# A change to a kernel

A Trainium2 kernel in raw Bass. Each change is traced through the code before it is run; then its result is given, and at the end why.

## The inputs

From the reference program:

~~~python
kernel_name = 'mk_decoder_preln_d1_seqx_r4_af5c03'
~~~

The reference program's inputs, by name, type and shape:

~~~text
x: float32 [8, 256, 512]
ctx_2048: float32 [8, 256, 512]
L0_attn_Wq: float32 [512, 512]
L0_attn_Wkv: float32 [512, 512]
L0_attn_Wo: float32 [512, 512]
L0_attn_bo: float32 [512]
L0_xattn_ssm_kernel: float32 [32, 512]
L0_xattn_D: float32 [32]
L0_ffn_gate_w: float32 [64, 512]
L0_ffn_e_bias: float32 [64]
L0_ffn_w1: float32 [64, 256, 512]
L0_ffn_w2: float32 [64, 512, 256]
L0_ffn_shared_up_w: float32 [1024, 512]
L0_ffn_shared_down_w: float32 [512, 1024]
~~~

## The kernel

This version passes the check below. Parts that the changes do not touch are left out, as marked.

~~~python
import numpy as np
from contextlib import ExitStack
import concourse.bass as bass
from concourse import mybir
P = 128
B, S, D = 8, 256, 512
T = B * S
NT = T // P
DC = D // P
H, KVH, HD = 16, 8, 32
NEG = -1e9
WIN, GLOB = 128, 64
# ... lines 13 to 17 left out
E, K, NG, TKG, CAP, I = 64, 6, 8, 4, 128, 256
SHD = 1024
# ... lines 20 to 22 left out
ODD, EVEN = list(range(1, NT, 2)), list(range(0, NT, 2))
# ... lines 24 to 26 left out
class Fills:
    def __init__(self, before, names, times=1):
        self.before, self.at, per = list(before), {}, [0] * NBANK
        for name, bank in names:
# ... lines 31 to 34 left out
        self.after = [a + times * b for a, b in zip(before, per)]
    def bank(self, name):
        return self.at[name][0]
    def free(self, name, i=0):
        bank, n = self.at[name]
# ... lines 40 to 44 left out
    def filled(self, name, i=0):
        bank, n = self.at[name]
        return (self.before[bank] + n + 1) + i * self.per[bank]
def program(nc, a, out):
    f32, u32 = mybir.dt.float32, mybir.dt.uint32
    ALU, ACT, AX = mybir.AluOpType, mybir.ActivationFunctionType, mybir.AxisListType
    V, G, A, TE = nc.vector, nc.gpsimd, nc.scalar, nc.tensor
# ... lines 52 to 55 left out
    with ctx:
        def sb(name, shape, dt=f32):
# ... lines 58 to 60 left out
        X = sb("residual", [P, NT, D])
        QT2 = sb("features_T", [P, DC, T])
        x3T = QT2
        ident = sb("ident", [P, P])
# ... lines 65 to 84 left out
        def carve(shape, at=None, rows=P):
            n = int(np.prod(shape))
            if at is not None:
                place[0] = at
            v = arena[0:rows, place[0]:place[0] + n]
            place[0] += n
            assert place[0] <= AREA, place[0]
            if len(shape) > 1:
                names = "abcde"[:len(shape)]
                v = v.rearrange(f"p ({' '.join(names)}) -> p {' '.join(names)}",
                                **{c: s for c, s in zip(names, shape)})
            return v
# ... lines 97 to 121 left out
        by_parity = X[:].rearrange("p (g k) d -> p g k d", g=2)
# ... lines 123 to 129 left out
        tring = carve([NTR, D], at=0)
        cring = carve([NTR, DC * B, 12])
        O2 = carve([DC, B, S])
        kvb = carve([NTR, DC * B, NPAIR], at=11904)
# ... lines 134 to 140 left out
        wfixed = carve([4, 2048], at=16896)
        suT = carve([DC, SHD])
        sdT = carve([SHD // P, D])
        gwT = carve([DC, E])
        ebias = carve([E])
        tri = carve([64])
        NX = 4
        W = carve([NT, E], at=9216)
        t1 = carve([NT, E])
        t2 = carve([NT, E])
        t3 = carve([NT, E])
        t4 = carve([NT, E])
        t5 = carve([NT, E])
        g1 = carve([NT, 8])
        g2 = carve([NT, 8])
        m8 = carve([NT, 8])
# ... lines 157 to 168 stand in the diff
        late = x3T.rearrange("p c (g b h t) -> p c g b h t", g=2, b=4, h=2)
        UE, NY = 8, 4
        GROUP = 2 * UE
        TILE_LINKS = {2: "first", 11: "late", GROUP - 1: "second"}
        xg = carve([UE, XW], at=8192)
        xgT = carve([2, DC, P])
        hrel = carve([2, 2, P])
# ... lines 176 to 178 left out
        htile = carve([SHD // P, 2 * P], at=0)
        tiles_out = X[:, 0:NT // 2, :].rearrange("p (g t) d -> p g t d", g=2)
        wlow = carve([2, 2048], at=2048)
        late_out = carve([4, D], at=6144)
        whigh = X[:, NT // 2:, :].rearrange("p (k t) d -> p k (t d)", k=2)
        wring = [wfixed[:, k, :] for k in range(4)] + [whigh[:, k, :] for k in range(2)] + [wlow[:, k, :] for k in range(2)]
        ps = ctx.enter_context(nc.psum_tensor("ps", [P, NBANK, 512], f32))
        full = [sem(f"bank{k}_filled") for k in range(NBANK)]
# ... lines 187 to 224 left out
        stats3_ready = sem("ln3_stats_ready")
        rstd3_ready = sem("ln3_rstd_ready")
        x3_ready = [sem(f"x3_slot{k}_ready") for k in range(NX)]
        x3_written = [sem(f"x3_slot{k}_written") for k in range(NX)]
        score_ready = sem("exp_logits_ready")
        sel_ready = sem("selection_ready")
# ... lines 231 to 233 left out
        idxf_ready = sem("slot_tokens_ready")
# ... lines 235 to 261 left out
        def pair_fills(i):
# ... lines 263 to 280 left out
            else:
                rot(("first", 0), ("first", 1))
            rot(*[("pv", 0, c) for c in range(2)])
            if not more:
                rot(("first", 2))
# ... lines 286 to 292 left out
            if not more:
                rot(("first", 3), ("end", "mid"), ("end", 1))
        for part in ("xT", "qk", "kqT"):
            prepared_fills(part)
        FA0 = Fills([0] * NBANK, names)
        FA = []
        for i in range(PAIRS):
            names = []
            pair_fills(i)
            FA.append(Fills(FA[-1].after if FA else FA0.after, names))
        FA1 = FA[-1]
# ... lines 304 to 310 stand in the diff
        for c in range(2):
            names += [(("up", c, j), j % 4) for j in range(SHD // P)]
        names += [(("dn", j), 4 + j) for j in range(4)]
        names += [(("idxT",), 0)]
        FS = Fills(FC.after, names)
        FE = Fills(FS.after, [(("xgT", s), s % 2) for s in range(UE)] + [(("h", s), 2 + s % 2) for s in range(UE)]
                   + [(("tile_up", k), 6) for k in range(2)] + [(("late",), 6)] + [(("tile_dn",), 7)],
                   E // UE)
        HEAD_LOOPS = SH // NTR - 4
        ASIDE = {19: ("o", 0), 20: ("o", 1), 21: ("o", 2), 22: ("o", 3),
                 28: ("x", 0), 29: ("x", 1), 30: ("x", 2), 31: ("x", 3)}
# ... lines 322 to 327 stand in the diff
        @block.sync
        def _(sp):
            for u in range(4):
                sp.dma_start(X[:, home(u), :], a["x"][u * P:(u + 1) * P, :]).then_inc(tile_loaded[u], 16)
            def load(dst, name, s):
                sp.dma_start(dst, a[name]).then_inc(s, 16)
            sp.wait_ge(tile_loaded[1], 16)
# ... lines 335 to 354 left out
            sp.dma_start(out[T:ROWS, :], zeros[:]).then_inc(zero_written, 16)
            sp.dma_start(xrows[T:ROWS, 0:D], zeros[:]).then_inc(zero_written, 16)
            sp.dma_start(xrows[T:ROWS, D:XW], zeros[:, 0:E]).then_inc(zero_written, 16)
            sp.wait_ge(pad_ready, 1)
            sp.dma_start(toep[:], kpad[:]).then_inc(toep_written, 16)
            sp.wait_ge(full[FA1.bank(("vmid",))], FA1.filled(("vmid",)))
# ... lines 361 to 370 left out
            for k, t in enumerate(ODD):
                sp.wait_ge(x3_ready[k % NX], k // NX + 1)
                sp.dma_start(xrows[t * P:(t + 1) * P, 0:D], x3[:, k % NX, :]).then_inc(x3_written[k % NX], 16)
            sp.wait_ge(gates_ready, 1)
            sp.dma_start(xrows[0:T, D:XW].rearrange("(t p) c -> p t c", p=P), W).then_inc(gates_written, 16)
            def load_expert(s, i):
                sp.dma_start(wring[s], a["wexp"][ds((i * UE + s) * P, P), :]).then_inc(wexp_loaded[s], 16)
            for k in range(NX):
                sp.wait_ge(x3_written[k], 16 * (NT // 2 // NX))
            for s in range(UE):
                if s == 4:
                    sp.wait_ge(upper_written, 16 * 2)
                if s == 6:
                    for first, last in ((0, 1), (2, 3)):
                        name = ("dn", last)
                        sp.wait_ge(empt[FS.bank(name)], FS.drained(name))
                        sp.dma_start(rows_by_parity(out[0:T, :])[:, 0, first:last + 1, :],
                                     X[:, first:last + 1, :]).then_inc(out_written, 16)
# ... lines 389 to 397 left out
        def _(pool):
# ... lines 399 to 450 left out
            def pair_products(s, i):
# ... lines 452 to 457 left out
                G.tensor_tensor(rows[:, :, :, 5:9], c[:, :, 0:4].unsqueeze(3).broadcast_to((P, M, 4, 4)),
                                c[:, :, 4:8].unsqueeze(2).broadcast_to((P, M, 4, 4)), ALU.mult)
                G.tensor_tensor(rows[:, :, :, 0:2], two[:, :, :, 0:1].broadcast_to((P, M, 4, 2)), two, ALU.mult)
                G.tensor_tensor(rows[:, :, :, 2], two[:, :, :, 1], two[:, :, :, 1], ALU.mult)
                for h in range(2):
                    ins = G.tensor_tensor(rows[:, :, 2 * h:2 * h + 2, 3:5],
                                          c[:, :, 4 * h:4 * h + 2].unsqueeze(3).broadcast_to((P, M, 2, 2)),
                                          c[:, :, 4 * h + 2:4 * h + 4].unsqueeze(2).broadcast_to((P, M, 2, 2)),
                                          ALU.mult)
# ... lines 467 to 477 left out
            def add_even(h):
                pool.wait_ge(aside_drained, aside_turn[h] + 1)
                for k in range(2):
                    at = home(2 * (2 * ASIDE[h][1] + k))
                    ins = G.tensor_tensor(X[:, at, :], X[:, at, :], oeven[:, k, :], ALU.add)
                ins.then_inc(even_added, 1)
            def rstd3(parity, n, first=0, end=NT // 2):
                pool.wait_ge(stats3_ready, n)
                r = rstd[:].rearrange("p (k g) -> p g k", g=2)[:, parity, first:end]
                G.tensor_tensor(r, r, minus_half[:, first:end], ALU.pow).then_inc(rstd3_ready, 1)
# ... lines 488 to 491 left out
            for h in range(HEAD_LOOPS * NTR, SH):
                if h + 2 < SH:
                    pair_products((h + 2) % NTR, (h + 2) // NTR)
                half_sums(h % NTR, h // NTR)
                if ASIDE.get(h + 1, " ")[0] == "o":
                    add_even(h + 1)
                if h == 24:
# ... lines 499 to 505 stand in the diff
            G.iota(slotno, [[1, P]], base=0, channel_multiplier=0, allow_small_or_imprecise_dtypes=True)
            G.drain()
            for k in range(4):
                G.iota(tile_rows[32 * k:32 * k + 32, 0:2], [[T // 8, 2]], base=32 + 64 * k, channel_multiplier=1,
                       allow_small_or_imprecise_dtypes=True)
            for k in range(4):
                G.iota(tile_rows[32 * k:32 * k + 32, 2:3], [[0, 1]], base=T // 8 + 64 * k, channel_multiplier=1,
                       allow_small_or_imprecise_dtypes=True)
            G.drain().then_inc(rev_ready, 1)
            def square(dst, src):
                G.tensor_tensor(dst, src, src, ALU.mult).then_inc(hid_ready, 1)
            for j in range(SHD // P):
                pool.wait_ge(empt[FS.bank(("up", 0, j))], FS.drained(("up", 0, j)))
                square(hid[:, j, :], hid[:, j, :])
            for j in range(SHD // P):
                pool.wait_ge(empt[FS.bank(("up", 1, j))], FS.drained(("up", 1, j)))
                if j < 4:
                    square(late[:, j, 0, :, 0, :], late[:, j, 0, :, 0, :])
# ... lines 524 to 530 stand in the diff
            G.drain()
            while width > 1:
                width //= 2
                G.tensor_tensor(t2[:, :, 0:width], t2[:, :, 0:width], t2[:, :, width:2 * width], ALU.add)
                G.drain()
            G.tensor_scalar(cnt, t2[:, :, 0], 1e-20, None, ALU.add)
            G.drain()
            G.tensor_tensor(cnt, cnt, minus_one[:], ALU.pow)
            G.drain()
            G.tensor_tensor(W, W, cnt.unsqueeze(2).broadcast_to((P, NT, E)), ALU.mult)
            G.drain()
            G.tensor_scalar(W, W, 2.5, None, ALU.mult).then_inc(gates_ready, 1)
            for k in range(NX):
                pool.wait_ge(x3_written[k], 16 * (NT // 2 // NX))
# ... lines 545 to 548 left out
            def gather(s):
                pool.indirect_dma_start(xg[:, s, :], None, xrows, bass.IndirectOffsetOnAxis(ap=idxg[:, s:s + 1], axis=0))\
                    .then_inc(xg_loaded[s], 16)
            def scatter(s, i, before):
# ... lines 553 to 556 left out
                pool.indirect_dma_start(out, bass.IndirectOffsetOnAxis(ap=idxs[:, s % NY:s % NY + 1], axis=0),
# ... lines 558 to 560 left out
                G.tensor_tensor(begun_mark[:], minus_half[:, 0:1], minus_half[:, 0:1], ALU.mult).then_inc(scatter_begun, 1)
            def scatter_tiles(which, before):
# ... lines 563 to 565 left out
                else:
                    g = ("first", "second").index(which)
# ... lines 568 to 598 left out
        def _(act):
            def load(dst, name, s):
                act.dma_start(dst, a[name]).then_inc(s, 16)
            def evacuate(fills, name, i, dst, src, scale=None):
                bank = fills.bank(name)
                act.wait_ge(full[bank], fills.filled(name, i))
                kw = {} if scale is None else {"scale": scale}
                A.activation(dst, src, ACT.Copy, **kw).then_inc(empt[bank], 1)
# ... lines 607 to 627 left out
            def gate_exps(i):
                act.wait_ge(asum_ready, i + 1)
                A.activation(edec, asum, ACT.Exp, scale=-1.0).then_inc(edec_ready, 1)
            def tokens_T(F, n):
                for u in range(4):
                    name = ("xT", u)
                    src = quad(F.bank(name))
                    if u == 2:
                        act.wait_ge(full[F.bank(name)], F.filled(name, n))
                        A.activation(xlnT[:, :, 1, 64:P], src[:, :, 0:64], ACT.Copy)
                        A.activation(xlnT[:, :, 1, 0:64], src[:, :, 64:P], ACT.Copy).then_inc(empt[F.bank(name)], 1)
                    else:
                        evacuate(F, name, n, xlnT[:, :, {0: 0, 1: 2, 3: 3}[u], :], src)
            def middle_v(F, n):
                bank = F.bank(("vmid",))
                act.wait_ge(full[bank], F.filled(("vmid",), n))
# ... lines 644 to 647 left out
            def qk_T(F, n):
                bank = F.bank(("kT", 0))
                act.wait_ge(full[bank], F.filled(("kT", 0), n))
# ... lines 651 to 690 left out
            load(ebias, "ebias", ffnw_loaded)
            load(tri, "tri", ffnw_loaded)
            A.drain()
            qv = QT2[:].rearrange("p l (b s) -> p (l b) s", b=B)
            def queries(s, i):
                h = i * NTR + s
                act.wait_ge(conv_used[s], i + 1)
                A.activation(qx[:, s, :, :], qv[:, :, ds(h * SD, SD)], ACT.Copy).then_inc(qx_ready, 1)
            def evacuate_even(h):
# ... lines 700 to 703 left out
                for k, bank in enumerate(aside_banks(h)):
                    t = 2 * (2 * n + k)
                    if what == "o":
                        ins = A.activation(oeven[:, k, :], ps[:, bank, :], ACT.Copy)
                    else:
                        ins = A.activation(x3T[:, :, t * P:(t + 1) * P], quad(bank), ACT.Copy)
# ... lines 710 to 724 left out
                    evacuate_even(h - 1)
            def hidden_out(c, j):
                bank = FS.bank(("up", c, j))
                act.wait_ge(full[bank], FS.filled(("up", c, j)))
                if c == 0:
                    dst, src = hid[:, j, :], ps[:, bank, :]
                else:
# ... lines 732 to 741 stand in the diff
            hidden_out(0, 0)
            for k, t in enumerate(ODD):
# ... lines 744 to 751 stand in the diff
            for c in range(2):
                for j in range(2 if c == 0 else 0, SHD // P):
                    hidden_out(c, j)
            with act.Fori(0, E // GROUP) as j:
                for r in range(GROUP):
                    s, i = r % UE, j * 2 + r // UE
                    evacuate(FE, ("xgT", s), i, xgT[:, s % 2, :, :], quad(FE.bank(("xgT", s))))
                    if r in (3, 5, 7, 9):
# ... lines 760 to 762 left out
                        act.wait_ge(full[6], FE.filled(("tile_up", q % 2), j * 2 + q // 2))
                        A.activation(htile[:, 2 * q:2 * q + 2, :].rearrange("p k t -> p (k t)"), ps[:, 6, :], ACT.Relu)\
                         .then_inc(empt[6], 1)
                    bank = FE.bank(("h", s))
                    act.wait_ge(full[bank], FE.filled(("h", s), i))
                    act.wait_ge(hsq_ready, i * UE + max(s, 1))
                    A.activation(hrel[:, s % 2, :, :].rearrange("p c t -> p (c t)"), ps[:, bank, 0:2 * P], ACT.Relu)\
                     .then_inc(empt[bank], 1)
        @block.vector
        def _(dve):
            def heads(v):
                return v.rearrange("p (h d) -> p h d", d=HD)
            def scores_out(F, n, b, c):
                for g in range(4 + 1):
                    if g < 4:
                        bank = F.bank(("s", b, c, g))
                        dve.wait_ge(full[bank], F.filled(("s", b, c, g), n))
                        V.scalar_tensor_tensor(prob[:, b, 4 * c + g, :, :],
# ... lines 781 to 783 left out
                                               op0=ALU.mult, op1=ALU.add).then_inc(empt[bank], 1)
                    if g:
                        dve.wait_ge(empt[F.bank(("s", b, c, g - 1))], F.drained(("s", b, c, g - 1), n))
                        V.tensor_reduce(negmax[:, b, 4 * c + g - 1, :], prob[:, b, 4 * c + g - 1, :, :],
                                        axis=AX.X, op=ALU.max, negate=True).then_inc(max_ready, 1)
            def probs_T(F, n, b, c):
                name = ("pT", b, c, 1)
                bank = F.bank(name)
                dve.wait_ge(full[bank], F.filled(name, n))
                V.tensor_copy(pT[:, 4 * c:4 * c + 4, 1, :], ps[:, bank, :].rearrange("p (g t) -> p g t", g=4))\
                 .then_inc(empt[bank], 1)
            def inverse_sums(b, c, i):
                dve.wait_ge(exp_ready, i * 16 + (2 * b + c + 1) * 4)
                V.reciprocal(rinv[:, b, 4 * c:4 * c + 4, :], rowsum[:, b, 4 * c:4 * c + 4, :]).then_inc(inverse_ready, 1)
            def attended(F, n, b, c=1):
                name = ("pv", b, c)
                bank = F.bank(name)
                dve.wait_ge(full[bank], F.filled(name, n))
# ... lines 802 to 812 left out
            def value_means(F, n):
                bank = F.bank(("vmean",))
                dve.wait_ge(full[bank], F.filled(("vmean",), n))
                V.tensor_scalar(vmean, ps[:, bank, 0:2 * B].rearrange("p (c b) -> p c b", c=2).unsqueeze(2)
                                .broadcast_to((P, 2, 4, B)), 1.0 / S, None, ALU.mult).then_inc(empt[bank], 1)
            def first_rows(F, n, j):
                bank = F.bank(("first", j))
                dve.wait_ge(bo_added, j + 1)
                dve.wait_ge(full[bank], F.filled(("first", j), n))
# ... lines 822 to 825 left out
            def first_stats(F, n, j):
                bank = F.bank(("first", j))
                dve.wait_ge(empt[bank], F.drained(("first", j), n))
# ... lines 829 to 832 left out
            def project(F, key, part, i):
# ... lines 834 to 836 left out
                dve.wait_ge(full[bank], F.filled((key, part)))
# ... lines 838 to 845 left out
            def ln2_stats(F, key, part, i):
                bank = F.bank((key, part))
                dve.wait_ge(empt[bank], F.drained((key, part)))
# ... lines 849 to 871 left out
            def gate_sums():
                V.drain()
                V.tensor_reduce(asum, xln, axis=AX.X, op=ALU.add, apply_absolute_value=True).then_inc(asum_ready, 1)
# ... lines 875 to 883 left out
            def upper_v(F, n):
                bank = F.bank(("vhi",))
                dve.wait_ge(full[bank], F.filled(("vhi",), n))
# ... lines 887 to 890 left out
            def rotate(F, n, m):
# ... lines 892 to 895 left out
                dve.wait_ge(full[bank], F.filled(("q", m), n))
# ... lines 897 to 905 left out
                dve.wait_ge(full[bank], F.filled(("k", m), n))
# ... lines 907 to 911 left out
            def upper_keys(F, n):
                for b in range(2):
                    name = ("kT", 1 + b)
                    bank = F.bank(name)
                    dve.wait_ge(full[bank], F.filled(name, n))
# ... lines 917 to 981 left out
            def ln2(t):
                V.tensor_scalar(xl2[:, t % 4, :], X[:, home(t), :], meanvar[:, t, 0:1], rstd[:, t:t + 1],
                                ALU.subtract, ALU.mult).then_inc(xl2_ready, 1)
            def ln2_variances(first, end):
# ... lines 986 to 989 left out
                V.tensor_scalar(rstd[:, first:end], meanvar[:, first:end, 1], EPS, None, ALU.add).then_inc(stats2_ready, 1)
# ... lines 991 to 1001 left out
            def features_T(t):
                bank = FQ.bank(("x2T", t))
                dve.wait_ge(full[bank], FQ.filled(("x2T", t)))
                V.tensor_copy(QT2[:, :, t * P:(t + 1) * P], ps[:, bank, :].rearrange("p (c t) -> p c t", c=4))\
                 .then_inc(empt[bank], 1)
            for t in range(2, NT):
                if t == NT - 4:
                    dve.wait_ge(rstd2_ready, 2)
                if t >= 4:
                    dve.wait_ge(full[FQ.bank(("x2T", t - 4))], FQ.filled(("x2T", t - 4)))
# ... lines 1012 to 1015 left out
            def head_products(s, i):
# ... lines 1017 to 1033 left out
                V.tensor_tensor(view(pr, 18, (32, 2 * M), (8, 2), (1, 2)), view(y, 3, (32, 2 * M), (1, 2), (16, 2)),
                                view(q, 0, (4, 2 * M), (0, 2), (1, 2)), ALU.mult).then_inc(conv_used[s], 1)
            def head_sums(s, i):
# ... lines 1037 to 1040 left out
                V.tensor_reduce(o[:, 2 * B:, :], halfsum[:, s % 2], axis=AX.X, op=ALU.add).then_inc(conv_done, 1)
# ... lines 1042 to 1083 left out
            def odd_sums(first, end):
                for k in range(first, end + 1):
                    if k < end:
                        t = ODD[k]
                        bank = FC.bank(("o", t))
                        dve.wait_ge(full[bank], FC.filled(("o", t)))
                        V.tensor_tensor(X[:, home(t), :], X[:, home(t), :], ps[:, bank, :], ALU.add).then_inc(empt[bank], 1)
                    if k > first:
                        before = ODD[k - 1]
                        dve.wait_ge(empt[FC.bank(("o", before))], FC.drained(("o", before)))
                        ln3_stats(before)
                ln3_variances(1, first, end)
            def odd_ln3(first, end):
                dve.wait_ge(rstd3_ready, 2 if first == 0 else 3)
                for k in range(first, end):
                    if k >= NX:
                        before = ("x3T", ODD[k - NX])
                        dve.wait_ge(full[FC.bank(before)], FC.filled(before))
                        dve.wait_ge(x3_written[k % NX], 16 * (k // NX))
                    ln3(x3[:, k % NX, :], ODD[k]).then_inc(x3_ready[k % NX], 1)
            odd_sums(0, NX)
            dve.wait_ge(aside_filled, 8)
            dve.wait_ge(x3e_written, 16 * (NT // 2))
            odd_ln3(0, NX)
            odd_sums(NX, NT // 2)
            odd_ln3(NX, NT // 2)
            dve.wait_ge(ffnw_loaded, 16 * 5)
            tile64 = (P, NT, E)
# ... lines 1112 to 1125 stand in the diff
            flat4 = t4.rearrange("p t e -> p (t e)")
            flat5 = t5.rearrange("p t e -> p (t e)")
            NP8 = NT * NG
            hi4 = flat3[:, 0:4 * NP8].rearrange("p (n e) -> p n e", e=4)
            lo4 = flat3[:, 4 * NP8:8 * NP8].rearrange("p (n e) -> p n e", e=4)
            V.tensor_tensor(hi4, v[:, :, 0:4], v[:, :, 4:8], ALU.max)
            V.tensor_tensor(lo4, v[:, :, 0:4], v[:, :, 4:8], ALU.min)
            V.drain()
            hi2, mn2, mx2, lo2 = (flat4[:, 2 * k * NP8:2 * (k + 1) * NP8].rearrange("p (n e) -> p n e", e=2)
# ... lines 1135 to 1141 left out
            hi1, mn1, mx1, lo1 = (flat5[:, k * NP8:(k + 1) * NP8].rearrange("p (n e) -> p n e", e=1) for k in range(4))
# ... lines 1143 to 1148 left out
            V.tensor_tensor(g1.rearrange("p t g -> p (t g)").unsqueeze(2), hi1, lo1, ALU.add)
            V.drain()
            gg = (P, NT, NG, NG)
            other = g1.unsqueeze(2).broadcast_to(gg)
            own = g1.unsqueeze(3).broadcast_to(gg)
            gt3 = t3.rearrange("p t (g h) -> p t g h", h=NG)
            eq4 = t4.rearrange("p t (g h) -> p t g h", h=NG)
            V.tensor_tensor(gt3, other, own, ALU.is_gt)
            V.tensor_tensor(eq4, other, own, ALU.is_equal)
            V.drain()
            V.tensor_tensor(t4, t4, tri.unsqueeze(1).broadcast_to(tile64), ALU.mult)
            V.drain()
            V.tensor_tensor(t3, t3, t4, ALU.add)
            V.drain()
            V.tensor_reduce(g2, gt3, axis=AX.X, op=ALU.add)
# ... lines 1164 to 1174 stand in the diff
                V.max(m8[:, t, :], t3[:, t, :])
            V.drain()
            kth = m8[:, :, K - 1:K].broadcast_to(tile64)
# ... lines 1178 to 1197 stand in the diff
                bank = FC.bank(("selT", q))
                dve.wait_ge(full[bank], FC.filled(("selT", q)))
                V.tensor_tensor(key[:, q * 512:(q + 1) * 512], ps[:, bank, :], rev[:, q * 512:(q + 1) * 512],
                                ALU.mult).then_inc(empt[bank], 1)
            V.drain()
            def best_keys(dst, src, rounds):
                for r in rounds:
                    left = src[:, 8 * r:T // 2]
                    V.max(dst[:, 8 * r:8 * r + 8], left)
                    V.drain()
                    if r < CAP // 8 - 1:
                        V.match_replace(left, dst[:, 8 * r:8 * r + 8], left, 0.0)
                        V.drain()
            def shared_out(j):
                bank = FS.bank(("dn", j))
                dve.wait_ge(full[bank], FS.filled(("dn", j)))
                V.tensor_tensor(X[:, j, :], X[:, j, :], ps[:, bank, :], ALU.add)\
                 .then_inc(empt[bank], 1)
            best_keys(best[:, 0:CAP], key, range(11))
            shared_out(0)
            best_keys(best[:, 0:CAP], key, range(11, 14))
            shared_out(1)
            best_keys(best[:, 0:CAP], key, range(14, CAP // 8))
# ... lines 1221 to 1223 left out
            V.scalar_tensor_tensor(kvals, lower, 0.0, upper, op0=ALU.is_equal, op1=ALU.mult)
# ... lines 1225 to 1228 left out
            V.tensor_scalar(idxf, kvals, -1.0, float(T), ALU.mult, ALU.add)
            V.drain()
            V.tensor_tensor(empty, empty, slotno, ALU.mult)
            V.drain()
            V.tensor_tensor(idxf, idxf, empty, ALU.add).then_inc(idxf_ready, 1)
            shared_out(2)
            bank = FS.bank(("idxT",))
            dve.wait_ge(full[bank], FS.filled(("idxT",)))
# ... lines 1237 to 1256 left out
            def experts(j, count, end=False):
                for r in range(1, count + 1):
                    if r < GROUP - 1 or not end:
                        hidden_squared((r + 1) % UE, j * 2 + (r + 1) // UE)
                    if r in (11, 14):
                        b = (r - 11) // 3
                        dve.wait_ge(full[7], FE.filled(("tile_dn",), j * 2 + b))
# ... lines 1264 to 1268 left out
                    if r - 1 in late_rounds(end):
                        half = late_rounds(end).index(r - 1)
                        dve.wait_ge(full[6], FE.filled(("late",), j * 2 + half))
# ... lines 1272 to 1275 left out
                    if r in (2, 4, 6, 8):
# ... lines 1277 to 1279 left out
                        V.tensor_tensor(units, units, units, ALU.mult).then_inc(htile_ready, 1)
# ... lines 1281 to 1287 left out
        def _(pe):
            def fill(fills, name, i=0):
                bank = fills.bank(name)
                pe.wait_ge(empt[bank], fills.free(name, i))
                return bank
# ... lines 1293 to 1301 left out
            def product(out_ap, pairs):
                for n, (lhsT, rhs) in enumerate(pairs):
                    ins = TE.matmul(out_ap, lhsT, rhs, start=(n == 0), stop=(n == len(pairs) - 1))
                return ins
# ... lines 1306 to 1317 left out
            def scores(F, n, b, c):
                for q in range(QB):
                    m, half = (0, b) if q == 0 else (1 + b, q - 1)
# ... lines 1321 to 1332 left out
            def attend(F, n, b):
                for c in range(2):
                    wait_drained(F, n, [("pT", b, c, q) for q in range(QB)], ("pv", b, c))
                    bank = fill(F, ("pv", b, c), n)
                    for q in range(QB):
                        at = q if b else (2, 0, 1)[q]
# ... lines 1339 to 1357 left out
            def first_rows(F, n, j):
                wait_drained(F, n, [("mean_out",)], ("first", j))
# ... lines 1360 to 1362 left out
            def project(F, key, part, i):
# ... lines 1364 to 1369 left out
                at = {0: 0, "mid": P, 1: 2 * P}[part]
                product(ps[:, bank, :], [(oT[:, k, at:at + P], wo[:, k, :]) for k in range(4)]).then_inc(full[bank], 1)
# ... lines 1372 to 1459 left out
            def convolve(s, i, asides=0):
# ... lines 1461 to 1463 left out
                for lt in range(DC):
                    if asides and lt == 2:
                        pe.wait_ge(aside_drained, asides)
                    ins = product(ps[:, 4 * (s % 2) + lt, :].rearrange("p (u n) -> p u n", n=16)[:, :, 0:9],
# ... lines 1468 to 1471 left out
            def transpose_even(h):
# ... lines 1473 to 1478 left out
                for k, bank in enumerate(aside_banks(h)):
                    for c in range(DC):
                        src = O2[:, c, 2 * n + k, 0:P] if what == "o" else x3e[:, k, c * P:(c + 1) * P]
                        ins = TE.transpose(ps[:, bank, c * P:(c + 1) * P], src, ident[:])
                ins.then_inc(aside_filled, 1)
            for t in range(NT):
# ... lines 1485 to 1488 left out
                bank = fill(FQ, ("x2T", t))
                pe.wait_ge(xl2_ready, t + 1)
                for c in range(DC):
                    ins = TE.transpose(ps[:, bank, c * P:(c + 1) * P], xl2[:, t % 4, c * P:(c + 1) * P], ident[:])
# ... lines 1493 to 1496 left out
                for s in range(NTR):
                    convolve((s + 1) % NTR, i + (s + 1) // NTR)
            for h in range(HEAD_LOOPS * NTR + 1, SH):
                if h in ASIDE:
                    transpose_even(h)
                convolve(h % NTR, h // NTR, aside_turn[h] + 1 if h in ASIDE else 0)
            def logits(t):
# ... lines 1504 to 1513 stand in the diff
                for j in js:
                    bank = fill(FS, ("up", c, j))
                    product(ps[:, bank, :].rearrange("p (a t) -> p a t", t=P),
                            [(suT[:, k, j * P:(j + 1) * P], tiles[k]) for k in range(DC)]).then_inc(full[bank], 1)
            def shared_down(js):
                pe.wait_ge(hid_ready, SHD // P)
                for j in js:
                    bank = fill(FS, ("dn", j))
                    product(ps[:, bank, :], [(hid[:, k, j * P:(j + 1) * P], sdT[:, k, :])
                                             for k in range(SHD // P)]).then_inc(full[bank], 1)
            def transpose_odd(first, end):
                for k in range(first, end):
                    t = ODD[k]
                    bank = fill(FC, ("x3T", t))
                    pe.wait_ge(x3_ready[k % NX], k // NX + 1)
                    for c in range(DC):
                        ins = TE.transpose(ps[:, bank, c * P:(c + 1) * P], x3[:, k % NX, c * P:(c + 1) * P], ident[:])
                    ins.then_inc(full[bank], 1)
                    if k > first:
                        logits(ODD[k - 1])
                logits(ODD[end - 1])
            pe.wait_ge(ffnw_loaded, 16 * 5)
            pe.wait_ge(conv_used[NTR - 2], SH // NTR + 1)
            for k, t in enumerate(EVEN):
# ... lines 1538 to 1540 left out
            pe.wait_ge(conv_done, SH + 2)
            for t in ODD:
                bank = fill(FC, ("o", t))
                for c in range(DC):
                    ins = TE.transpose(ps[:, bank, c * P:(c + 1) * P], O2[:, c, t // 2, P:2 * P], ident[:])
                ins.then_inc(full[bank], 1)
            shared_up(0, range(1))
            transpose_odd(0, NX)
# ... lines 1549 to 1555 stand in the diff
                for k in range(4):
# ... lines 1557 to 1567 stand in the diff
                for c in range(DC):
                    ins = TE.transpose(ps[:, bank, c * P:(c + 1) * P], xg[:, s, c * P:(c + 1) * P], ident[:])
                ins.then_inc(full[bank], 1)
            def hidden(s, i):
                pe.wait_ge(empt[FE.bank(("xgT", s))], FE.drained(("xgT", s), i))
                pe.wait_ge(wexp_loaded[s], i * 16 + 16)
                bank = fill(FE, ("h", s), i)
                for j in range(2):
                    ins = product(ps[:, bank, j * P:(j + 1) * P],
# ... lines 1577 to 1579 left out
            def outputs(s, i):
                pe.wait_ge(hsq_ready, i * UE + (s + 2))
                pe.wait_ge(y_ready[(s - 2) % NY], i * (UE // NY) + ((s - 2) // NY + 2))
                product(ps[:, 4 + s % 2, :], [(hsq[:, s % 2, j, :], wring[s][:, DC * I + j * D:DC * I + (j + 1) * D])
                                              for j in range(2)]).then_inc(y_filled[s], 1)
            def tile_part(r, j):
                rows = [x3T[:, c, :].rearrange("p (g k h m a) -> p g h a k m", g=2, k=4, h=2, a=2)
                        [:, ds(j >> 1, 1), 1, ds(j & 1, 1), :, :].rearrange("p g a k m -> p (g a k) m") for c in range(DC)]
                if r in (1, 3, 5, 7):
                    q = r // 2
                    bank = fill(FE, ("tile_up", q % 2), j * 2 + q // 2)
                    for u in range(2):
                        ins = product(ps[:, bank, u * 2 * P:(u + 1) * 2 * P].rearrange("p (k m) -> p k m", k=4),
                                      [(suT[:, c, (2 * q + u) * P:(2 * q + u + 1) * P], rows[c]) for c in range(DC)])
                    ins.then_inc(full[bank], 1)
                if r in (9, 10, 12, 13):
                    b, half = (r - 9) // 3, (r - 9) % 3
                    if half == 0:
                        pe.wait_ge(htile_ready, j * 4 + 4)
                        fill(FE, ("tile_dn",), j * 2 + b)
                    for k in range(4 * half, 4 * half + 4):
                        ins = TE.matmul(ps[:, 7, :], htile[:, k, :].rearrange("p (m b) -> p b m", b=2)[:, b, :], sdT[:, k, :],
                                        start=(k == 0), stop=(k == 7))
                    if half:
                        ins.then_inc(full[7], 1)
            def late_part(j, half):
                pe.wait_ge(hid_ready, 2 * (SHD // P))
                bank = fill(FE, ("late",), j * 2 + half)
                for b in range(2):
                    ins = product(ps[:, bank, b * P:(b + 1) * P],
# ... lines 1610 to 1615 left out
            for k in (4, 5):
                pe.wait_ge(empt[k], FS.all_drained(k))
# ... lines 1618 to 1633 left out
def constants():
    f = np.float32
    half = HD // 2
# ... lines 1637 to 1686 left out
~~~

## The check

Each version is built for the chip and then run in the instruction-level simulator with its race detector on. The run must end, and the outputs must be finite and agree with the reference within bounds. A version can fail by a data race, a semaphore race, a deadlock, NaN or inf, wrong values, a read of memory that it has not written, or a refusal by the build. The simulator fills memory that was never written with NaN and refuses most reads of bytes that still belong to an earlier tile.

## Change 1, to the kernel above

~~~diff
--- before.py
+++ after.py
@@ -157,12 +157,12 @@
         cnt = carve([NT])
         assert place[0] <= 16896, place[0]
         sel = carve([NT // 2, 2, E], at=8192)
-        rev = carve([T // 2], at=12288)
-        key = carve([T // 2])
+        key = carve([T // 2], at=13312)
         best = carve([2 * CAP])
         kvals = carve([P], rows=E)
         empty = carve([P], rows=E)
         idxf = carve([P], rows=E)
+        rev = carve([T // 2], at=4096)
         slotno = carve([P], rows=E)
         hid = carve([SHD // P, D], at=0)
         hlate = carve([SHD // P // 2, D], at=6144)
@@ -304,7 +304,7 @@
         FQ = Fills(FA1.after, [(("x2T", t), 4 + t % 4) for t in range(NT)])
         names = [(("o", t), 4 + k % 4) for k, t in enumerate(ODD)]
         names += [(("x3T", t), 4 + k % 4) for k, t in enumerate(ODD)]
-        names += [(("logit", 0), 3), (("logit", 1), 3)]
+        names += [(("logit", 0), 3), (("logit", 1), 3), (("logit", 2), 2)]
         names += [(("selT", q), 4 + q) for q in range(2)]
         FC = Fills(FQ.after, names)
         names = []
@@ -322,6 +322,9 @@
         aside_turn = {h: k for k, h in enumerate(sorted(ASIDE))}
         def aside_banks(h):
             return 4 * (h % 2) + 2, 4 * (h % 2) + 3
+        def by_logit_part(v, part):
+            g, first, end = ((0, 0, NT // 2), (1, 0, NX), (1, NX, NT // 2))[part]
+            return v.rearrange("p (k g) e -> p g k e", g=2)[:, g, first:end, :]
         def late_rounds(end):
             return (4, 8) if end else (4, 14)
         block = ctx.enter_context(nc.Block())
@@ -499,7 +502,6 @@
                     rstd3(0, 1)
             rstd3(1, 2, 0, NX)
             rstd3(1, 3, NX, NT // 2)
-            pool.wait_ge(sel_ready, 1)
             for h in range(2):
                 G.iota(rev[h * E:(h + 1) * E, :], [[-1, T // 2]], base=T - h * (T // 2), channel_multiplier=0,
                        allow_small_or_imprecise_dtypes=True)
@@ -524,7 +526,9 @@
                 else:
                     pool.wait_ge(full[FS.bank(("up", 1, SHD // P - 1))], FS.filled(("up", 1, SHD // P - 1)))
                     square(late[:, j - 4, 1, :, 0, :], hlate[:, j - 4, :].rearrange("p (b t) -> p b t", b=4))
-            G.tensor_tensor(W, t2, t1, ALU.mult)
+            by_half = lambda v: v.rearrange("p (h k) e -> p k h e", h=2)
+            pool.wait_ge(sel_ready, 1)
+            G.tensor_tensor(by_half(W), sel, by_half(t1), ALU.mult)
             G.drain()
             width = E // 2
             G.tensor_tensor(t2[:, :, 0:width], W[:, :, 0:width], W[:, :, width:2 * width], ALU.add)
@@ -732,10 +736,12 @@
                     src = ps[:, bank, :].rearrange("p (m b) -> p b m", b=4)
                     dst = late[:, j, 0, :, 0, :] if j < 4 else hlate[:, j - 4, :].rearrange("p (b m) -> p b m", b=4)
                 A.activation(dst, src, ACT.Relu).then_inc(empt[bank], 1)
-            def logits_out(parity):
-                bank = FC.bank(("logit", parity))
-                act.wait_ge(full[bank], FC.filled(("logit", parity)))
-                A.activation(t1.rearrange("p (k g) e -> p g k e", g=2)[:, parity], ps[:, bank, :].rearrange("p (t e) -> p t e", e=E),
+            def logits_out(part):
+                bank = FC.bank(("logit", part))
+                act.wait_ge(full[bank], FC.filled(("logit", part)))
+                dst = by_logit_part(t1, part)
+                n = dst.shape[1] * E
+                A.activation(dst, ps[:, bank, 0:n].rearrange("p (t e) -> p t e", e=E),
                              ACT.Exp, scale=-1.0).then_inc(empt[bank], 1)
             act.wait_ge(full[FC.bank(("o", ODD[-1]))], FC.filled(("o", ODD[-1])))
             logits_out(0)
@@ -744,8 +750,9 @@
                 name = ("x3T", t)
                 evacuate(FC, name, 0, x3T[:, :, t * P:(t + 1) * P], quad(FC.bank(name)))
                 if k == NX - 1:
+                    logits_out(1)
                     hidden_out(0, 1)
-            logits_out(1)
+            logits_out(2)
             act.dma_start(rows_by_parity(out[0:T, :])[:, 1, :, :], by_parity[:, 1, :, :]).then_inc(upper_written, 16)
             act.wait_ge(even_added, NT // 4)
             act.dma_start(rows_by_parity(out[0:T, :])[:, 0, 4:8, :], X[:, 4:8, :]).then_inc(upper_written, 16)
@@ -1112,14 +1119,14 @@
             V.memset(W, 1.0)
             V.drain()
             V.memset(W[:, :, 0:1], 0.0)
-            for k in range(2):
-                half = t1.rearrange("p (k g) e -> p g k e", g=2)[:, k]
+            for k in range(3):
+                part = by_logit_part(t1, k)
                 dve.wait_ge(empt[FC.bank(("logit", k))], FC.drained(("logit", k)))
-                V.tensor_scalar(half, half, 1.0, None, ALU.add)
+                V.tensor_scalar(part, part, 1.0, None, ALU.add)
                 V.drain()
-                V.reciprocal(half, half)
-            V.drain()
-            V.tensor_tensor(t2, t1, ebias.unsqueeze(1).broadcast_to(tile64), ALU.add)
+                V.reciprocal(part, part)
+                V.drain()
+                V.tensor_tensor(by_logit_part(t2, k), part, ebias.unsqueeze(1).broadcast_to(part.shape), ALU.add)
             V.drain()
             v = t2.rearrange("p t (g e) -> p (t g) e", e=8)
             flat3 = t3.rearrange("p t e -> p (t e)")
@@ -1164,11 +1171,9 @@
             V.drain()
             V.tensor_scalar(g2, g2, TKG - 0.5, None, ALU.is_lt)
             V.drain()
-            V.tensor_scalar(g1, g2, 1e30, -1e30, ALU.mult, ALU.add)
+            V.tensor_scalar(g1, g2, 3e38, -3e38, ALU.mult, ALU.add)
+            V.drain()
             V.tensor_tensor(t3.rearrange("p t (g e) -> p (t g) e", e=8), v,
-                            g2.rearrange("p t g -> p (t g)").unsqueeze(2).broadcast_to((P, NP8, 8)), ALU.mult)
-            V.drain()
-            V.tensor_tensor(t3.rearrange("p t (g e) -> p (t g) e", e=8), t3.rearrange("p t (g e) -> p (t g) e", e=8),
                             g1.rearrange("p t g -> p (t g)").unsqueeze(2).broadcast_to((P, NP8, 8)), ALU.add)
             V.drain()
             for t in range(NT):
@@ -1178,20 +1183,20 @@
             V.tensor_tensor(t4, t3, kth, ALU.is_gt)
             V.tensor_tensor(t5, t3, kth, ALU.is_equal)
             V.drain()
-            V.tensor_reduce(cnt, t4, axis=AX.X, op=ALU.add)
+            V.tensor_tensor(g1[:, :, 0:K - 1], m8[:, :, 0:K - 1], m8[:, :, K - 1:K].broadcast_to((P, NT, K - 1)), ALU.is_gt)
             V.tensor_tensor_scan(t2.rearrange("p t e -> p (t e)"), W.rearrange("p t e -> p (t e)"), flat5, 0.0,
                                  ALU.mult, ALU.add)
             V.drain()
+            V.tensor_reduce(cnt, g1[:, :, 0:K - 1], axis=AX.X, op=ALU.add)
+            V.drain()
             V.tensor_scalar(cnt, cnt, -1.0, K + 0.5, ALU.mult, ALU.add)
             V.drain()
             V.tensor_tensor(t2, t2, cnt.unsqueeze(2).broadcast_to(tile64), ALU.is_lt)
             V.drain()
             V.tensor_tensor(t2, t2, t5, ALU.mult)
             V.drain()
-            V.tensor_tensor(t2, t2, t4, ALU.add)
-            V.drain()
-            V.tensor_copy(sel.rearrange("p k h e -> p h k e"), t2.rearrange("p (h k) e -> p h k e", h=2))\
-             .then_inc(sel_ready, 1)
+            in_halves = lambda v: v.rearrange("p (h k) e -> p k h e", h=2)
+            V.tensor_tensor(sel, in_halves(t2), in_halves(t4), ALU.add).then_inc(sel_ready, 1)
             V.drain()
             dve.wait_ge(rev_ready, 1)
             for q in range(2):
@@ -1504,10 +1509,11 @@
                 if t in ODD:
                     name = ("x3T", t)
                     pe.wait_ge(empt[FC.bank(name)], FC.drained(name))
-                bank = fill(FC, ("logit", t % 2))
-                ins = product(ps[:, bank, (t // 2) * E:(t // 2 + 1) * E],
+                part, k = (0, t // 2) if t in EVEN else (1 + t // 2 // NX, t // 2 % NX)
+                bank = fill(FC, ("logit", part))
+                ins = product(ps[:, bank, k * E:(k + 1) * E],
                               [(x3T[:, c, t * P:(t + 1) * P], gwT[:, c, :]) for c in range(DC)])
-                if t >= NT - 2:
+                if t in (EVEN[-1], ODD[NX - 1], ODD[-1]):
                     ins.then_inc(full[bank], 1)
             def shared_up(c, js):
                 tiles = [x3T[:, k, :].rearrange("p (a h t) -> p a h t", h=2, t=P)[:, 4 * c:4 * c + 4, 0, :] for k in range(DC)]
@@ -1549,7 +1555,7 @@
             shared_up(0, range(1, 2))
             transpose_odd(NX, NT // 2)
             shared_up(0, range(2, SHD // P))
-            shared_up(1, range(3))
+            shared_up(1, range(2))
             pe.wait_ge(sel_ready, 1)
             for q in range(2):
                 bank = fill(FC, ("selT", q))
@@ -1557,11 +1563,17 @@
                     ins = TE.transpose(ps[:, bank, k * P:(k + 1) * P],
                                        sel[:, 4 * q + k, :, :].rearrange("p h e -> p (h e)"), ident[:])
                 ins.then_inc(full[bank], 1)
-            shared_up(1, range(3, SHD // P))
-            shared_down(range(4))
-            pe.wait_ge(idxf_ready, 1)
-            bank = fill(FS, ("idxT",))
-            TE.transpose(ps[:, bank, 0:E], idxf, ident[0:E, 0:E]).then_inc(full[bank], 1)
+            shared_up(1, range(2, SHD // P))
+            shared_down(range(3))
+            bank = fill(FS, ("dn", 3))
+            for k in range(SHD // P):
+                if k == SHD // P // 2:
+                    pe.wait_ge(idxf_ready, 1)
+                    at = fill(FS, ("idxT",))
+                    TE.transpose(ps[:, at, 0:E], idxf, ident[0:E, 0:E]).then_inc(full[at], 1)
+                ins = TE.matmul(ps[:, bank, :], hid[:, k, 3 * P:4 * P], sdT[:, k, :], start=(k == 0),
+                                stop=(k == SHD // P - 1))
+            ins.then_inc(full[bank], 1)
             def tokens_T(s, i):
                 pe.wait_ge(xg_loaded[s], i * 16 + 16)
                 bank = fill(FE, ("xgT", s), i)
~~~

### Trace

1. Hunks in order.
- Arena: `rev` moves from 12288 to 4096, `key` pinned at 13312; `slotno` follows `rev`.
- `FC`: new fill `("logit", 2)` on bank 2.
- `by_logit_part`: part 0 even tiles, part 1 odd k 0..3, part 2 odd k 4..7.
- Pool: `wait_ge(sel_ready, 1)` leaves the place before the `rev` iotas.
- Pool: that wait now precedes the gate product, which reads `sel` instead of `t2`.
- ACT: `logits_out(part)` reads `ps[:, bank, 0:n]`.
- ACT: `logits_out(1)` at `k == NX - 1`, `logits_out(2)` after the loop.
- DVE: sigmoid and bias per part, three parts.
- DVE: group mask becomes `v + g1`, constant 3e38.
- DVE: `cnt` from `m8` through `g1`; `sel` written by the final add.
- PE: `logits` chooses part and column; three `full` increments.
- PE: `shared_up(1, ...)` split 2/6; the `idxT` transpose sits inside the `("dn", 3)` group.

2. Addresses in elements. `rev` is T // 2 = 1024 wide: 4096..5120. Then `slotno` 5120..5248. `key` 13312..14336 is where it was (12288 + 1024). `hid` is 8 × 512: 0..4096; `hlate` 6144..8192; `sel` 8192..9216; `W` 9216, `t1` 10240, `t2` 11264, `t3` 12288. No FFN-phase buffer carved in the printed lines overlaps 4096..5248 except `wlow` (2048..6144), loaded from `s == 6` on behind `empt` of the `dn` fills.

3. Who else owns 4096..5248? `tring` starts at 0, then `cring`, then `O2` of DC·B·S = 8192 elements, then `kvb` at 11904. `NTR` is left out, but the bounds are fixed: `O2` must end by 11904, so it starts at or below 3712, and it is 8192 long, so it ends at or above 8192. With `HEAD_LOOPS * NTR` ≤ 19 and `SH` = 32 suggested by `ASIDE`, NTR = 4 gives `tring` 2048, `cring` 4·32·12 = 1536, `O2` 3584..11776. Either way 4096..5248 lies inside `O2`. With start 3584: offsets 512..1664 of c = 0, so `O2[:, 0, b, :]` for b = 2..5 (`rev`) and `O2[:, 0, 6, 0:128]` (`slotno`).

4. Who reads those bytes late? PE: `TE.transpose(ps[:, bank, c * P:(c + 1) * P], O2[:, c, t // 2, P:2 * P], ident[:])` for t in ODD, behind `pe.wait_ge(conv_done, SH + 2)`. For c = 0: t = 5, b = 2, elements 4224..4352; t = 7, 4480..4608; t = 9, 4736..4864; t = 11, 4992..5120. All four lie in `rev`.

5. Does anything order the iotas after those reads now that `sel_ready` is gone? The last Pool wait before them is `rstd3(1, 3, NX, NT // 2)`: `pool.wait_ge(stats3_ready, 3)`. In DVE, `odd_sums(NX, NT // 2)` waits `full` of `("o", t)` for t = 9..15, adds, waits `empt`, and ends in `ln3_variances(1, first, end)`, the third variance call matching n = 3. `full` of `("o", 15)` is incremented on the last transpose of the whole `for t in ODD` loop, and the Trainium skill, "TensorE: Matmul & The Clock Gate", states that matmuls start and end in program order. So every `O2` read on PE, the even ones in `transpose_even` included, precedes the iotas. The body of `ln3_variances` is left out; the counts 1, 2, 3 match its calls. The DVE writes of `O2` precede `conv_done`, which PE waited on. The suspicion closes on `pool.wait_ge(stats3_ready, n)`.

6. Readers of `rev` and `slotno`: DVE behind `dve.wait_ge(rev_ready, 1)`, posted on `G.drain()`. Later overwrite by `wlow`: SP waits drained `("dn", 1)` and `("dn", 3)`; `shared_out(2)` is issued after the `slotno` multiply and two drains, and `shared_out(3)` is left out, drained `("dn", 3)` being its increment. The `tile_rows` iotas also run earlier now; the place of `tile_rows` is left out. `hid` was already written by ACT in this phase over `O2`, behind `full` of `("o", ODD[-1])`.

7. Logit fills. Bank 3: part 0 filled at t = 14, drained by `logits_out(0)`; part 1: t = 1, 3, 5, 7 give t // 2 = 0..3, part 1, k 0..3, increment at `ODD[3]` = 7. t = 9..15 give t // 2 = 4..7, part 2, k 0..3, increment at 15. n = 512, 256, 256 matches `dst.shape[1] * E`. Each product has its own `start` and disjoint columns, none open at once. `logits(7)` waits drained `("x3T", 7)`, which ACT posts just before `logits_out(1)` waits: no cycle.

8. Bank 2 order. `FC` places `("logit", 2)` before `FS`'s `("up", 0, 2)`. PE issues `transpose_odd(NX, NT // 2)` (logit 2) before `shared_up(0, range(2, ...))`; ACT issues `logits_out(2)` before `hidden_out(0, 2)`. Fill and drain orders agree. `("up", 0, 0)` and `("up", 0, 1)` use banks 0, 1. Earlier convolve use of bank 2 ended before bank 3's first logit fill by the same wait (`conv_used`).

9. DVE sigmoid: each part waits `drained(("logit", k))`, drains between add, reciprocal, add; the next part touches other tiles; a `V.drain()` follows the loop. `part.shape` is (P, 8 or 4, E), broadcast legal.

10. Mask: g2 = 1 gives 3e38 − 3e38 = 0; g2 = 0 gives −3e38, below fp32 max 3.4028e38; adding v of order 1 stays finite. Selected groups keep v exactly. `cnt`: entries of the top 5 strictly above the 6th equal the count over all 64, since anything above `kth` is in the top 5. `g1` is reused after drains; the reduce follows a drain.

11. `sel`: `in_halves` maps tile h·8 + k to `sel[:, k, h, :]`, as the old copy did; `by_half` on `W` and `t1` matches. Pool's product reads `sel`, overwrites `W` and later `t2`, `cnt`; all of DVE's uses precede the `sel_ready` instruction through drains, and the moved wait stands before them. Previously `rev` lay over `t3`, which is what the old wait guarded. `xg` at 8192 is gathered later on the same Pool queue, after several drains.

12. Deadlock? Pool squares now start before `sel_ready`, only loosening order. In `("dn", 3)`: bank 7, waits `idxf_ready` mid-group; DVE posts it after `shared_out(0)`, `shared_out(1)` (banks 4, 5, already filled), then `shared_out(2)`, then waits `idxT` full, which PE posts before finishing bank 7. Bank 0 for `idxT` is freed by ACT's `("up", 1, 4)` drain. `shared_down(range(3))` carries the `hid_ready` wait.

13. The transpose inside the open group writes bank 0; the Trainium skill, "PSUM — Partial Sum Buffer", states that the first-matmul flag clears bits only in the bank holding the output, so bank 7's sum survives.

14. Forecast. No fault was followed to a failure. The riskiest new access is the `rev` iota over `O2`, closed by `pool.wait_ge(stats3_ready, 3)` through `full` of `("o", 15)`. Remaining risk lies in left-out carves and `tile_rows`, which would show as a data race. The version is expected to pass.

Verdict before the run: it passes the check (chance of passing: 72 in 100).

### Result

The version failed with a data race.

~~~text
RaceCondition: Serialization hazard (Pool instruction with Q7 core 4 writing SBUF partitions 64-79 then Pool instruction with Q7 core 0 writing SBUF partitions 64-79): the earlier instruction is Pool instruction #289 and engine Pool is only synchronized with Pool instructions through #288 when the current instruction issues; two Q7 cores both reading, or both writing, the same 16 SBUF partitions at the same time can corrupt data and hang the Pool engine (seen on trn2 hardware). Make the Pool engine wait for the earlier instruction's completion before it issues the current one.
Earlier instruction:
I-687 :  PL TensorTensor wait:S[ln3_stats_ready]>=3 out=[dt.float32@rstd_set+9:[[16, 128], [2, 4]]] in=[dt.float32@rstd_set+9:[[16, 128], [2, 4]], dt.float32@minus_half_set+4:[[16, 128], [1, 4]]] op=AluOpType.pow  update:S[ln3_rstd_ready]++1
Current instruction:
I-689 :  PL Iota out=[dt.float32@arena_set+2205696:[[34400, 64], [1, 1024]]] pattern=[[-1, 1024]] base=1024 channel_multiplier=0 
~~~

## Trying a fix

The message pairs two Pool writes: I-687, Pool instruction #289, is the `ALU.pow` of `rstd3(1, 3, NX, NT // 2)`; I-689 is the `rev` iota for `h` = 1. Offset 2205696 = 64 × 34400 + 4096, so that iota starts at partition 64. Cores count from the start partition: 64-79 belong to core 4 in the 128-partition power, to core 0 in the iota. The wait `stats3_ready` >= 3 precedes the power and says nothing of its end. The removed `pool.wait_ge(sel_ready, 1)` had covered it, since DVE waits `rstd3_ready` >= 3 in `odd_ln3` before selecting. A repair must supply the power's completion before the `h` = 1 iota without waiting for the selection. A drain after the last `rstd3` does so. The later `tile_rows` iotas already follow a drain.

~~~diff
--- before.py
+++ after.py
@@ -503,4 +503,5 @@
             rstd3(1, 2, 0, NX)
             rstd3(1, 3, NX, NT // 2)
+            G.drain()
             for h in range(2):
                 G.iota(rev[h * E:(h + 1) * E, :], [[-1, T // 2]], base=T - h * (T // 2), channel_multiplier=0,
~~~

The drain ends the power before either `rev` iota is issued. The two iotas write disjoint halves, `slotno` starts at partition 0 like the first, and the next drain precedes `tile_rows`. The drain waits only for earlier Pool work, so it adds no cycle and no semaphore count. The remaining risk is a second fault behind this one: the place of `tile_rows` is left out, and its iotas now run before the selection ends. A pass is the likelier outcome. Chance of passing: 84 in 100.

The patched version passed the check.

The pass confirms that the drain cures the fault: Pool finishes the last power before any `rev` iota, while the selection wait stays moved. The drain also orders that power before the first `rev` iota, which starts at partition 0 and does not need it. `pool.wait_ge(rstd3_ready, 3)` at the same place would serve as well. The patched version was not run on a chip.

## Why change 1 failed

Two Q7 cores must not both read, or both write, the same 16 partitions at once; the message states this rule, and raises it here for writes to two different tensors. The Trainium skill, "GPSIMD Engine Reference", states that consecutive Pool instructions are no barrier between cores. In the passing kernel the protection was indirect: `sel_ready` reached Pool only after DVE had seen the power's completion. The message reports corruption and hangs on trn2.

The trace in hindsight. Step 5 asked only whether the iotas follow PE's reads of `O2`, and ended "The suspicion closes on `pool.wait_ge(stats3_ready, n)`". That holds for `O2`, but no step compared the iotas with the Pool power in front of them, from which the moved `sel_ready` wait no longer separates them.

Step 11 assumed the moved wait had one purpose: "`rev` lay over `t3`, which is what the old wait guarded". Following `sel_ready` back through `odd_ln3(NX, NT // 2)` to `rstd3_ready` would have shown the second one. The slice `rev[h * E:(h + 1) * E, :]` with E = 64 starts at partition 64 for `h = 1`, and the printed `G.drain()` before the partition-offset `tile_rows` iotas was a hint.

Step 6 miscounts: one `V.drain()`, not two, stands between the `slotno` multiply and `shared_out(2)`. Step 14 is wrong to call the `rev` iota over `O2` the riskiest new access, to place the remaining risk in left-out carves and `tile_rows`, and to expect a pass: the fault lay in printed lines, between the power and the `h = 1` iota, which the `stats3_ready` wait does not order.

To carry over. When a Pool wait is removed or moved, follow its semaphore back to see whether it also implied completion of an earlier Pool instruction. Where two Pool compute instructions, not only neighbours, both read or both write the same 16 partitions, and their operands start at different partitions so that different cores serve them, look for a drain or a completion wait between them, direct or through another engine, even when the bytes differ.
